# A change to a kernel

A Trainium2 kernel in raw Bass. Each change is traced through the code before it is run; then its result is given, and at the end why.

## The inputs

From the reference program:

~~~python
kernel_name = 'mk_adaln_d1_jaxref_r4_26d60f'
~~~

The reference program's inputs, by name, type and shape:

~~~text
L0_attn_X: float32 [2, 1024, 512]
L0_attn_W_in: float32 [512, 1536]
L0_attn_b_in: float32 [1536]
L0_attn_W_out: float32 [512, 512]
L0_attn_b_out: float32 [512]
L0_attn_gamma: float32 [512]
L0_attn_beta: float32 [512]
L0_ffn_gate_w: float32 [512, 8]
L0_ffn_w_gate: float32 [8, 512, 352]
L0_ffn_w_up: float32 [8, 512, 352]
L0_ffn_w_down: float32 [8, 352, 512]
L0_ffn_sw_gate: float32 [512, 704]
L0_ffn_sw_up: float32 [512, 704]
L0_ffn_sw_down: float32 [704, 512]
L0_c: float32 [2, 512]
L0_wmod: float32 [512, 3072]
~~~

## The kernel

This version passes the check below. Parts that the changes do not touch are left out, as marked.

~~~python
import numpy as np
import concourse.bass as bass
from concourse import mybir
from contextlib import ExitStack
F32, F32R, I32 = mybir.dt.float32, mybir.dt.float32r, mybir.dt.int32
ALU, ACT, AX = mybir.AluOpType, mybir.ActivationFunctionType, mybir.AxisListType
P = 128
B, S, D = 2, 1024, 512
T = B * S
NT = T // P
NB = NT // B
GT = 4
GN = GT * P
NG = T // GN
DC = D // P
Q4 = P // 4
ROT = D // 2
EPS = 1e-5
E, H, HS = 8, 352, 704
SM = [min(P, HS - P * m) for m in range(-(-HS // P))]
RM = [min(P, H - P * m) for m in range(-(-H // P))]
NS, NR = len(SM), len(RM)
CT = 5
CAP = (CT - 1) * P + P // 2
CR = [min(P, CAP - P * j) for j in range(CT)]
ROUNDS = -(-T // CAP)
MORE = 2 * T // (CAP + 1)
ENTRIES = E + MORE + (E + MORE) % 2
COLS = ENTRIES * CT
# ... lines 30 to 35 stand in the diff
BY_VECTOR = ("c1", "mod", "qbias", "a0", "a1")
SLOT_A = {1: ["s1"], 2: ["sin_b"], 3: ["q0"], 4: ["q2"]}
SLOT_B = {0: ["sin_a", "cos_a"], 1: ["c1"], 2: ["cos_b"], 3: ["q1"], 4: ["q3"], 5: ["mod"], 6: ["qbias"], 9: ["a0"]}
def build(nc, X, W_in, b_in, W_out, b_out, gamma, beta, gate_w, w_gate, w_up, w_down,
          sw_gate, sw_up, sw_down, c, wmod, cos_t, sin_t, out):
# ... lines 41 to 46 left out
    with ctx:
        ctx.enter_context(nc.allow_non_contiguous_dma(reason="vectors of a few hundred values"))
        def sem(name):
            return ctx.enter_context(nc.semaphore(name))
        def region(stack):
            return lambda name, shape, dt=F32: stack.enter_context(nc.sbuf_tensor(name, shape, dt))
        sb = region(ctx)
# ... lines 54 to 60 stand in the diff
            al("xt_head", [P, NG // 2, 2 * DC * GN])
            slots = al("slots", [P, 4, 4 * D])
# ... lines 63 to 69 stand in the diff
            ksb = al("ksb", [P, 2, D])
            tq = al("tq", [P, 2, D])
# ... lines 72 to 90 left out
        bc_s = sb("bc_s", [P, B, D])
        bc_c = sb("bc_c", [P, B, D])
# ... lines 93 to 96 left out
        bc_sb, bc_cb, bc_g = bc_s, bc_gb, bc_c
# ... lines 98 to 171 left out
        with ExitStack() as routing:
# ... lines 173 to 178 left out
            both = al("both", [P, NT, E])
# ... lines 180 to 188 left out
        ewst = sb("ewst", [P, 2, NR * D])
# ... lines 190 to 193 left out
        with ExitStack() as one_hot_phase:
            al = region(one_hot_phase)
            hot_row = al("hot_row", [P, HOTS, P], F32R)
            hot_col = al("hot_col", [P, HOTS, 3, COLS], F32R)
            iota_c = al("iota_c", [P, max(P, COLS)])
# ... lines 199 to 204 stand in the diff
        early = slots[:, 0:2, :].rearrange("p s (h n) -> p (s h) n", h=2)
        rawkv = [slots[:, 2 + i, :].rearrange("p (k n) -> p k n", k=DC) for i in range(2)]
        cos, sin = slots[:, 0, 0:S], slots[:, 0, S:2 * S]
        MOD_SLOT = (2, 3, 1, 0)
        bank = [ctx.enter_context(nc.psum_tensor(f"bank{i}", [P, GN], F32)) for i in range(8)]
        T_BANKS, K_BANKS, V_BANKS, W_BANK, MISC_BANK = (0, 1), (2, 4), (3, 5), 6, 7
# ... lines 211 to 216 stand in the diff
            return bank[(6, 7, 0)[t % 3] if t < NT - GT else (6, 7)[t % 2]]
        consts, marks = sem("consts"), sem("marks")
        c_in, small_in, brow_in = sem("c_in"), sem("small_in"), sem("brow_in")
        early_in = [sem(f"early_in{k}") for k in range(DC)]
# ... lines 221 to 227 stand in the diff
        mod_rows, mod_out = sem("mod_rows"), sem("mod_out")
        ga_in, sb_in, cb_in, gb_in = sem("ga_in"), sem("sb_in"), sem("cb_in"), sem("gb_in")
# ... lines 230 to 258 left out
        s_down_mm, s_row = sem("s_down_mm"), sem("s_row")
# ... lines 260 to 262 left out
        ew_hi, ew_lo = sem("ew_hi"), sem("ew_lo")
        gi_ready, si_ready, picked_in = sem("gi_ready"), sem("si_ready"), [sem(f"picked_in{i}") for i in range(2)]
# ... lines 265 to 277 stand in the diff
            j = t % GT
            return xt[:, t // GT, part, :, j * P:(j + 1) * P]
# ... lines 280 to 283 left out
        def _(sp):
            def load_shared_in(k):
                at, full = slice(k * P, (k + 1) * P), HS - SM[-1]
                sp.dma_start(sgraw[:, k, 0:HS], sw_gate[at, :]).then_inc(sg_in[k], 16)
                sp.dma_start(sgraw[:, k, UP_LAST:UP_COL], sw_up[at, full:HS]).then_inc(sg_in[k], 16)
                sp.dma_start(sgraw[:, k, UP_COL:], sw_up[at, 0:full]).then_inc(sg_in[k], 16)
            def load_shared_down():
                full = (NS - 1) * P
                sp.dma_start(sdraw[:, 0:NS - 1, :], sw_down[0:full, :].rearrange("(k p) n -> p k n", p=P))\
                    .then_inc(sd_in, 16)
                for at in (0, SM[-1]):
                    sp.dma_start(sdraw[at:at + SM[-1], NS - 1, :], sw_down[full:HS, :]).then_inc(sd_in, 16)
            def load_x(n):
                if n >= GT:
                    sp.wait_ge(x_read, n - GT + 1)
# ... lines 299 to 305 stand in the diff
                                 src[2 * h * P:2 * (h + 1) * P, :].rearrange("(k p) n -> p k n", k=2)).then_inc(arrives, 16)
            def spread_mod(v, dst, arrives):
                sp.dma_start(dst[:, :, :], mod_d[:, v * D:(v + 1) * D].partition_broadcast(P)).then_inc(arrives, 16)
            for k in range(DC):
                sp.dma_start(early[:, k, :], wmod[k * P:(k + 1) * P, 0:2 * D]).then_inc(early_in[k], 16)
# ... lines 311 to 348 left out
            for v, part in enumerate((1, 0, 0, 1)):
                sp.dma_start(mod_d[:, v * D:(v + 1) * D], mrow[Q4 * v:Q4 * v + B, part, :]).then_inc(mod_out, 16)
# ... lines 351 to 383 left out
            def store_s(t):
                sp.wait_ge(s_row, t + 1)
# ... lines 386 to 388 left out
            def load_expert(w, par, pieces=range(3)):
                e = w if isinstance(w, int) else nc.sync.value_load(ent[0:1, bass.ds(w, 1)], min_val=0, max_val=E - 1)
                before = None if isinstance(w, int) else [sp.snap(3 * w + q - 1) for q in range(3)]
                for q in pieces:
                    slot = (par + q) % 2
# ... lines 394 to 397 left out
                    if q < 2:
                        src = (w_gate, w_up)[q][bass.ds(e, 1), :, :].rearrange("e (k p) n -> p (e k) n", p=P)
                        dst = ewst[:, slot, 0:DC * H].rearrange("p (k n) -> p k n", k=DC)
                        sp.dma_start(dst, src).then_inc(ew_in[q], 16)
                    else:
                        full = H // P
                        dst = ewst[:, slot, 0:full * D].rearrange("p (k n) -> p k n", k=full)
                        src = w_down[bass.ds(e, 1), 0:full * P, :].rearrange("e (k p) n -> p (e k) n", p=P)
                        sp.dma_start(dst, src).then_inc(ew_in[q], 16)
# ... lines 407 to 428 left out
        def _(pool):
# ... lines 430 to 498 left out
            def gather(w, par):
                pool.tensor_copy(gi[:, par, :], gidx[:, bass.ds(w * CT, CT)]).then_inc(gi_ready, 1)
                pool.wait_ge(gi_ready, w + 1)
                if not isinstance(w, int):
                    pool.wait_ge(rt_mm, CT * (w - 1))
# ... lines 504 to 510 left out
            def scatter(u, par):
                pool.tensor_copy(si[:, par, :], tab[:, bass.ds(u * CT, CT)]).then_inc(si_ready, 1)
                pool.wait_ge(si_ready, u + 1)
                for j in range(CT):
                    pool.wait_ge(y_ready, CT * u + j + 1 + 1)
                    pool.nop(nofuse=True)
                    pool.indirect_dma_start(out=out, out_offset=bass.IndirectOffsetOnAxis(ap=si[0:CR[j], par, j:j + 1], axis=0),
                                            in_=y[0:CR[j], j, :], in_offset=None, compute_op=ALU.add).then_inc(y_out, 16)
                pool.wait_ge(y_out, 16 * CT * (u + 1))
# ... lines 520 to 539 left out
        def _(act):
            def shared_in_hi(k):
                act.wait_ge(sg_in[k], 48)
                nc.scalar.activation(sgu[:, 0, k, :], sgraw[:, k, :], ACT.Copy).then_inc(sg_hi, 1)
            def shared_down_hi(half):
                act.wait_ge(sd_in, 48)
                at = slice(half * NS // 2, (half + 1) * NS // 2)
                nc.scalar.activation(sd[:, 0, at, :], sdraw[:, at, :], ACT.Copy).then_inc(sd_hi, 1)
# ... lines 548 to 552 left out
            def bias_row_hi(i):
                act.wait_ge(bias_mm, i + 1)
                nc.scalar.activation((bk, bv)[i][:, :], bank[(W_BANK, MISC_BANK)[i]][:, :], ACT.Copy).then_inc(bias_hi, 1)
# ... lines 556 to 561 left out
            def tokens_hi(t):
# ... lines 563 to 565 left out
                nc.scalar.activation(tokens(t, 0), chunked(bank[T_BANKS[t % 2]][:, :]), ACT.Copy).then_inc(t_hi, 1)
            def k_row(t):
# ... lines 568 to 570 left out
                nc.scalar.activation(ksb[:, t % 2, :], bank[K_BANKS[t % 2]][:, :], ACT.Copy).then_inc(k_copied, 1)
# ... lines 572 to 582 left out
            def read_misc(name):
# ... lines 584 to 590 left out
                else:
                    half = slice(0, GT) if name[-1] == "a" else slice(GT, NB)
# ... lines 593 to 598 left out
            def a_rows(b):
                act.wait_ge(w_mm, NB * (b + 1))
                nc.scalar.activation(arow[:, b, :], bank[W_BANK][:, b * ROT:(b + 1) * ROT], ACT.Copy).then_inc(arow_ready, 1)
            def scaled_q(b, k):
# ... lines 603 to 608 left out
                nc.scalar.activation(swq[:, 0, k, :], wqT[:, k, :], ACT.Copy, scale=a_col[:, b, k:k + 1]).then_inc(swq_hi, 1)
            act.wait_ge(c_in, 16 * B)
            nc.scalar.activation(scT[:, :, :], cT[:, :, :], ACT.Silu)
            nc.scalar.activation(scw[:, :, :, :], cT[:, :, :].unsqueeze(3).to_broadcast([P, DC, B, Q4 // B]),
                                 ACT.Silu).then_inc(sc_ready, 1)
            act.wait_ge(first_mm, 1)
            nc.scalar.activation(mrow[:, 0, :], bank[MISC_BANK][:, :], ACT.Copy).then_inc(first_row, 1)
            act.wait_ge(spread_mm, 1)
            nc.scalar.activation(bc_s[:, 0, :], bank[K_BANKS[0]][:, :], ACT.Copy).then_inc(s0_ready, 1)
# ... lines 618 to 627 left out
            for t in range(NT):
# ... lines 629 to 643 left out
                if t in (7, 8):
                    act.wait_ge(wo_in, 32)
                    for k in (2 * (t - 7), 2 * (t - 7) + 1):
                        nc.scalar.activation(wo[:, 0, k, :], rawo[:, k, :], ACT.Copy).then_inc(wo_hi, 1)
# ... lines 648 to 656 left out
            def m_block_hi(b, i):
                act.wait_ge(m32_ready, DC * b + i + 1)
                nc.scalar.activation(mw[:, b, 0, i, :], m32[:, i, :], ACT.Copy).then_inc(m_hi, 1)
# ... lines 660 to 664 left out
            def tokens2_hi(t):
# ... lines 666 to 673 left out
                nc.scalar.activation(tokens(t, 0), src, ACT.Copy).then_inc(t2_hi, 1)
            def read_parts(g):
# ... lines 676 to 678 left out
                nc.scalar.activation(turned, bank[PART_BANK][:, 0:P], ACT.Copy).then_inc(parts_read, 1)
            def s_silu_of(g, m):
# ... lines 681 to 687 left out
                nc.scalar.activation(gbuf[n % 3][0:r, :], bank[gate_banks(g, m)[0]][0:r, :], ACT.Silu).then_inc(s_silu, 1)
            def s_hi_of(g, m):
# ... lines 690 to 694 left out
                nc.scalar.activation(gtS[0:r, m, 0, :], gbuf[n % 3][0:r, :], ACT.Copy).then_inc(s_hi, 1)
# ... lines 696 to 700 left out
            nc.scalar.activation(bh[:, :], junk[:, :], ACT.Copy).then_inc(bh_hi, 1)
# ... lines 702 to 720 left out
            def shared(g):
# ... lines 722 to 729 left out
                s_hi_of(g, NS - 1)
                if not g:
# ... lines 732 to 748 stand in the diff
                    act.wait_ge(rt_mm, CT * w + s + 1)
                    src = bank[RT_BANKS[(par + s) % 2]]
                    if s < DC:
                        nc.scalar.activation(ht[par][:, 0, s, 0:GN], src[:, :], ACT.Copy).then_inc(rt_hi, 1)
                    else:
                        nc.scalar.activation(ht[par][:, 0, :, GN:CAP], chunked(src[:, :])[:, :, 0:CR[-1]],
                                             ACT.Copy).then_inc(rt_hi, 1)
            def select_gb(u, par, j):
                if j == 0:
                    act.wait_ge(wc_ready, u + 1)
# ... lines 759 to 773 stand in the diff
                    act.wait_ge(down_mm, CT * u + 1)
                nc.scalar.activation(gtR[0:r, 0, m, half * HALF:(half + 1) * HALF], gbuf[c % 3][0:r, 0:HALF],
                                     ACT.Copy)\
                    .then_inc(r_hi, 1)
# ... lines 778 to 789 left out
            picked_hi(0, 0, range(CT))
# ... lines 791 to 795 left out
            nc.scalar.preload_act_table(ACT.Silu)
            def pair(first, last):
                for par in range(2):
# ... lines 799 to 806 stand in the diff
                        for j in GB_AT[c]:
# ... lines 808 to 810 left out
                    r_hi_of(u, par, 2 * NR - 1)
                    if ahead:
                        picked_hi(u + 1, 1 - par, ROWS_AT[2 * NR - 1])
# ... lines 814 to 819 left out
        def _(dve):
# ... lines 821 to 825 left out
            def shared_in_lo(k):
                dve.wait_ge(sg_hi, k + 1)
                dve.tensor_tensor(sgu[:, 1, k, :], sgraw[:, k, :], sgu[:, 0, k, :].bitcast(F32), ALU.subtract)\
                    .then_inc(sg_lo, 1)
            def shared_down_lo(half):
                dve.wait_ge(sd_hi, half + 1)
                at = slice(half * NS // 2, (half + 1) * NS // 2)
                dve.tensor_tensor(sd[:, 1, at, :], sdraw[:, at, :], sd[:, 0, at, :].bitcast(F32), ALU.subtract)\
# ... lines 834 to 861 left out
            def tokens_lo(t):
                dve.wait_ge(t_hi, t + 1)
                dve.tensor_tensor(tokens(t, 1), chunked(bank[T_BANKS[t % 2]][:, :]), tokens(t, 0).bitcast(F32),
                                  ALU.subtract).then_inc(t_lo, 1)
            def weights_lo(i, chunks=range(DC)):
                for k in chunks:
                    dve.wait_ge(w_hi, DC * i + k + 1)
                    dve.scalar_tensor_tensor(wkv[:, 1, i, k, :], rawkv[i][:, k, :], gb_col[:, 0, k:k + 1],
                                             wkv[:, 0, i, k, :].bitcast(F32), ALU.mult, ALU.subtract).then_inc(w_lo, 1)
            def bias_rows(i):
                dve.wait_ge(bias_hi, i + 1)
                dve.scalar_tensor_tensor((bk, bv)[i][:, :], (bk, bv)[i][:, :].bitcast(F32), nodd[:, :],
                                         bank[(W_BANK, MISC_BANK)[i]][:, :], ALU.mult, ALU.add).then_inc(bias_ready, 1)
# ... lines 875 to 895 left out
            def read_misc(name):
                src = bank[MISC_BANK]
                dve.wait_ge(misc_mm, MISC.index(name) + 1)
                if name == "c1":
                    dve.tensor_scalar_add(bc_c[:, 1, :], src[:, :], 1.0).then_inc(misc_read, 1)
                elif name == "qbias":
                    dve.wait_ge(bias_in, 32)
                    dve.tensor_tensor(q_col[:, 0, :], src[:, 0:DC], b_col[:, :], ALU.add).then_inc(misc_read, 1)
# ... lines 904 to 911 left out
                else:
                    value, gate = mrow[:, 0, :], mrow[:, 1, :]
# ... lines 914 to 924 left out
            def scaled_q_lo(b, k):
                dve.wait_ge(swq_hi, DC * b + k + 1)
                dve.scalar_tensor_tensor(swq[:, 1, k, :], wqT[:, k, :], a_col[:, b, k:k + 1],
                                         swq[:, 0, k, :].bitcast(F32), ALU.mult, ALU.subtract).then_inc(swq_lo, 1)
# ... lines 929 to 984 left out
            def y_bias(b):
                at = slice(0, P) if b == 0 else slice(Q4, 2 * Q4)
# ... lines 987 to 991 left out
            def y_bias_rows():
                dve.wait_ge(bh_hi, 1)
                dve.scalar_tensor_tensor(bh[:, :], bh[:, :].bitcast(F32), nodd[:, :], junk[:, :],
                                         ALU.mult, ALU.add).then_inc(bh_ready, 1)
            def residual_part(t):
                n, b = NT + t, t // NB
                dve.wait_ge(xh_ready, t + 1)
                dve.scalar_tensor_tensor(u[:, t % 2, :], bc_g[:, b, :], std1[:, t:t + 1], xring[:, n % GT, :],
                                         ALU.add, ALU.mult).then_inc(x_read, 1)
            def second_rows(t):
# ... lines 1002 to 1006 left out
                dve.scalar_tensor_tensor(rows[:, j, :], u[:, t % 2, :], mv1[:, t, 0:1], bank[Y_BANKS[t % 2]][:, :],
                                         ALU.add, ALU.add).then_inc(x2_ready, 1)
                dve.wait_ge(x2_ready, t + 1)
                statistics(rows[:, j, :], mv2[:, t, :], ve[:, 2, t:t + 1], ve3_ready)
            def ffn_rows(t):
# ... lines 1012 to 1018 left out
                dve.scalar_tensor_tensor(hx[:, j, :], hx[:, j, :], rs[:, 2, t:t + 1], bc_sb[:, b, :],
                                         ALU.mult, ALU.add).then_inc(h2_ready, 1)
            def tokens2_lo(t):
                dve.wait_ge(t2_hi, t + 1)
                dve.tensor_tensor(tokens(t, 1), chunked(bank[T2_BANKS[t % 2]][:, :]), tokens(t, 0).bitcast(F32),
                                  ALU.subtract).then_inc(t2_lo, 1)
            def s_mul_of(g, m):
# ... lines 1026 to 1028 left out
                up = bank[gate_banks(g, m)[0]][r:P, :] if r == P // 2 else bank[gate_banks(g, m)[1]][0:r, :]
                dve.tensor_tensor(gbuf[n % 3][0:r, :], gbuf[n % 3][0:r, :], up, ALU.mult)\
                    .then_inc(s_mul, 1)
            def s_lo_of(g, m):
# ... lines 1033 to 1035 left out
                to = gtS[:, m, 1, :] if r == P else gtS[r:P, m, 0, :]
# ... lines 1037 to 1048 left out
            for b in range(B):
                last = dve.tensor_tensor(bc_g[:, b, :], bc_c[:, b, :], bc_ga[:, b, :], ALU.mult)
# ... lines 1051 to 1078 left out
            def one_hots(first, n):
                for i in range(first, min(first + n, PAIRS)):
                    k, t, at = i // NT, i % NT, i % HOTS
                    if i >= HOTS:
                        dve.wait_ge(hot_mm, i - HOTS + 1)
                    col = sl[:, k, t, :]
# ... lines 1085 to 1108 left out
            def shared_rows(g, tiles=range(GT)):
                b = g // (NG // B)
                for j in tiles:
# ... lines 1112 to 1115 left out
                    dve.tensor_tensor(xrow[:, t % 2, :], xrow[:, t % 2, :], srow[:, t % 2, :], ALU.add).then_inc(s_row, 1)
# ... lines 1117 to 1131 left out
            def second_score():
                top(1)
                dve.tensor_tensor(both[:, :, :], oh[:, 0, :, :], oh[:, 1, :, :], ALU.add).then_inc(both_ready, 1)
# ... lines 1135 to 1140 left out
            def slot_counts():
# ... lines 1142 to 1147 left out
                step, at = 1, 1
                while step < NT:
# ... lines 1150 to 1152 left out
                    at, step = 3 - at, 2 * step
                assert at == 1
            def slot_entries():
# ... lines 1156 to 1160 left out
                while step < E:
                    to = 2 if was == 1 else 1
# ... lines 1163 to 1177 left out
                dve.tensor_scalar(loops[:, 1:2], cntf[:, 1:2], 2.0, E - 2.0, ALU.mult, ALU.add).then_inc(loops_ready, 1)
            def slots():
# ... lines 1180 to 1192 left out
                for r in range(2, ROUNDS):
                    link(dve.scalar_tensor_tensor(flat(rd), flat(rr), float(CAP * r), flat(rd), ALU.is_ge, ALU.add))
                link(dve.scalar_tensor_tensor(flat(rr), flat(rd), -float(CAP), flat(rr), ALU.mult, ALU.add))
                link(dve.tensor_single_scalar(flat(qq), flat(rr), float(P), ALU.is_ge))
                for r in range(2, CT):
                    link(dve.scalar_tensor_tensor(flat(qq), flat(rr), float(P * r), flat(qq), ALU.is_ge, ALU.add))
                link(dve.scalar_tensor_tensor(flat(rr), flat(qq), -float(P), flat(rr), ALU.mult, ALU.add))
                link(dve.tensor_scalar(flat(sl), flat(ix), float(CT), float(E * CT), ALU.mult, ALU.add))
                link(dve.tensor_tensor(flat(rd), flat(rd), flat(ahead), ALU.add))
                link(dve.scalar_tensor_tensor(flat(sl), flat(rd), float(CT), flat(sl), ALU.mult, ALU.add))
                link(dve.tensor_tensor(flat(sl), flat(sl), flat(qq), ALU.add))
                link(dve.tensor_copy(flat(wt_hi), flat(wt)))
                dve.tensor_tensor(flat(wt_lo), flat(wt), flat(wt_hi).bitcast(F32), ALU.subtract).then_inc(slots_ready, 1)
                dve.wait_ge(slots_ready, 1)
            def columns():
# ... lines 1208 to 1212 left out
                link(dve.tensor_tensor(wf, wf, src[:, 2, :], ALU.add))
                link(dve.scalar_tensor_tensor(w01[:, 0, :], idf[:, :], 0.0, tab[:, :], ALU.is_equal, ALU.mult))
                link(dve.tensor_tensor(idf[:, :], idf[:, :], w01[:, 0, :], ALU.add))
                link(dve.tensor_scalar_add(idf[:, :], idf[:, :], -1.0))
                dve.tensor_copy(tab[:, :], idf[:, :])
                dve.tensor_scalar_min(gidx[:, :], idf[:, :], float(T - 1))
                link(dve.scalar_tensor_tensor(w01[:, 0, :], idf[:, :], float(S), wf, ALU.is_lt, ALU.mult))
# ... lines 1220 to 1235 stand in the diff
                    dve.wait_ge(rt_hi, CT * w + s + 1)
                    src = bank[RT_BANKS[(par + s) % 2]][:, :]
                    at = (slice(s, s + 1), slice(0, GN)) if s < DC else (slice(0, DC), slice(GN, CAP))
                    src = src.rearrange("p (k t) -> p k t", k=1) if s < DC else chunked(src)[:, :, 0:CR[-1]]
                    dve.tensor_tensor(ht[par][:, 1, at[0], at[1]], src, ht[par][:, 0, at[0], at[1]].bitcast(F32),
                                      ALU.subtract).then_inc(rt_lo, 1)
            def turn_columns(w, par):
                dve.tensor_copy(wc[:, par, :, :], w01[:, :, bass.ds(w * CT, CT)]).then_inc(wc_ready, 1)
            def select_gb(u, par, j):
# ... lines 1245 to 1258 stand in the diff
                    .then_inc(r_lo, 1)
            def expert_rows(u, j, par):
                dve.wait_ge(down_mm, CT * u + j + 1 + 1)
                dve.wait_ge(gsel_ready, CT * u + j + 1)
# ... lines 1263 to 1265 left out
                dve.tensor_tensor(y[0:r, j, :], bank[DOWN_BANKS[(par + j) % 2]][0:r, :], gsel[0:r, j, :], ALU.mult)\
                    .then_inc(y_ready, 1)
# ... lines 1268 to 1293 left out
            for s in range(CT):
# ... lines 1295 to 1304 left out
            def pair(first, last):
                for par in range(2):
# ... lines 1307 to 1313 stand in the diff
                            expert_lo(u + 1, 1 - par, EW_AT[c])
# ... lines 1315 to 1318 left out
                    r_lo_of(u, 2 * NR - 1)
                    if ahead:
                        picked_lo(u + 1, 1 - par, ROWS_AT[2 * NR - 1])
# ... lines 1322 to 1325 left out
                    for j in range(CT):
# ... lines 1327 to 1331 left out
        def _(pe):
            def product3(dst, a, b, first, last):
                nc.tensor.matmul(dst, a[0], b[0], start=first, stop=False)
                nc.tensor.matmul(dst, a[0], b[1], start=False, stop=False)
                return nc.tensor.matmul(dst, a[1], b[0], start=False, stop=last)
# ... lines 1337 to 1346 left out
            def spread_row(to, b, i):
                at = b * Q4 // B
                return nc.tensor.matmul(bank[to][:, :], rowsel[:, at:at + 1].to_broadcast([P, P]), mrow[:, i, :],
                                        start=True, stop=True)
            def bias_row(i):
                to = bank[(W_BANK, MISC_BANK)[i]]
# ... lines 1353 to 1367 left out
            def kv_matmul(t, i):
                to = bank[(K_BANKS, V_BANKS)[i][t % 2]][:, :]
# ... lines 1370 to 1373 left out
                for k in range(DC):
                    if t == 0:
                        pe.wait_ge(w_lo, DC * i + k + 1)
                    product3(to, [tokens(t, s)[:, k, :] for s in range(2)], [wkv[:, s, i, k, :] for s in range(2)],
# ... lines 1378 to 1380 left out
                nc.tensor.matmul(to, pairs4[:, :].to_broadcast([P, P]), (bk, bv)[i][:, :], start=False, stop=True)\
                    .then_inc((k_mm, v_mm)[i], 1)
            def misc(name):
                n = MISC.index(name)
                to = bank[W_BANK if name == "cos_a" else MISC_BANK]
# ... lines 1386 to 1391 left out
                elif name[0:3] in ("sin", "cos"):
                    src = cos if name[0] == "s" else sin
                    pe.wait_ge(sincos if name[0] == "s" else sinsq, 1)
                    for j in range(GT):
                        at = (j + (GT if name[-1] == "b" else 0)) * P
                        last = nc.tensor.transpose(to[:, j * P:(j + 1) * P], src[:, at:at + P], ident[:, :])
                elif name == "qbias":
                    for m in range(DC):
                        for k in range(DC):
                            last = nc.tensor.matmul(to[:, m:m + 1], q_columns(k, m), gb_col[:, 1, k:k + 1],
                                                    start=k == 0, stop=k == DC - 1)
                elif name[0] == "q":
                    pe.wait_ge(wq_in, 32)
# ... lines 1405 to 1412 stand in the diff
                                                    slots[:, MOD_SLOT[k], v * D:(v + 1) * D],
                                                    start=k == 0, stop=k == DC - 1)
                else:
# ... lines 1416 to 1418 left out
                    for two in range(2):
                        nc.tensor.matmul(to[:, 0:2], arow[:, b, two:ROT:2], asel[:, 2 * two:2 * two + 2],
                                         start=two == 0, stop=two == 1)
                    for half in range(2):
                        last = nc.tensor.matmul(to[:, 2 + half:3 + half], arow[:, b, half * P:(half + 1) * P],
# ... lines 1424 to 1427 left out
            def weighted_sums(t):
                b, at = t // NB, t % 2
# ... lines 1430 to 1433 left out
                parts = (prod[:, at, D:], prod[:, at, ROT:D], tq[:, at, ROT:], tq[:, at, 0:ROT])
                for k, part in enumerate(parts):
                    last = nc.tensor.matmul(quarter(bank[W_BANK], k)[:, b * ROT:(b + 1) * ROT],
                                            wtok[:, t:t + 1].to_broadcast([P, Q4]), part,
# ... lines 1438 to 1488 left out
            def shared_gate_up(g, chunks=range(NS)):
                for m in chunks:
# ... lines 1491 to 1501 left out
                    gate, up = gate_banks(g, m)
# ... lines 1503 to 1523 left out
            def shared_down(g, pairs=range(GT // 2)):
                for pair in pairs:
                    for chunks in (range(NS - 1), range(NS - 1, NS)):
                        for j in (2 * pair, 2 * pair + 1):
                            t = GT * g + j
                            if chunks[0] == 0 and t >= 3:
                                pe.wait_ge(s_row, t - 2 if t < NT - GT else t - 1)
                            for m in chunks:
                                if j == 0 or m == NS - 1:
                                    pe.wait_ge(s_lo, NS * g + m + 1)
                                part = slice(j * P, (j + 1) * P)
                                if m < NS - 1:
                                    product3(s_down_bank(t)[:, :], [gtS[:, m, s, part] for s in range(2)],
                                             [sd[:, s, m, :] for s in range(2)], m == 0, False)
                                else:
                                    for s in range(2):
                                        last = nc.tensor.matmul(s_down_bank(t)[:, :], gtS[:, m, 0, part], sd[:, s, m, :],
# ... lines 1541 to 1547 left out
            def turn_rows(w, par, steps):
                for s in steps:
                    if s == 0:
                        if isinstance(w, int):
                            pe.wait_ge(cols_ready, 1)
                        pe.wait_ge(picked_in[par], 8 * CT * (w + 2 - par))
                    if not isinstance(w, int) or s >= 2:
                        pe.wait_ge(rt_lo, CT * w + s - 1)
                    for i in range(DC):
                        j, k = (i, s) if s < DC else (DC, i)
                        last = nc.tensor.transpose(bank[RT_BANKS[(par + s) % 2]][:, i * P:(i + 1) * P],
                                                   picked[par][:, j, k * P:(k + 1) * P], ident[:, :])
# ... lines 1560 to 1576 stand in the diff
            def expert_down(u, par):
                pe.wait_ge(ew_lo, 3 * u + 3)
                for j in range(CT):
                    if j == 0:
                        pe.wait_ge(r_lo, 2 * NR * u + NR + 1)
                    if j == 2:
# ... lines 1583 to 1592 stand in the diff
                if t >= 2:
# ... lines 1594 to 1596 left out
                for k in range(DC):
                    product3(to, [tokens(t, s)[:, k, :] for s in range(2)], [mw[:, b, s, k, :] for s in range(2)],
# ... lines 1599 to 1601 left out
                nc.tensor.matmul(to, pair1[:, b:b + 1].to_broadcast([P, P]), bh[:, :], start=False, stop=True)\
# ... lines 1603 to 1693 left out
~~~

## The check

Each version is built for the chip and then run in the instruction-level simulator with its race detector on. The run must end, and the outputs must be finite and agree with the reference within bounds. A version can fail by a data race, a semaphore race, a deadlock, NaN or inf, wrong values, a read of memory that it has not written, or a refusal by the build. The simulator fills memory that was never written with NaN and refuses most reads of bytes that still belong to an earlier tile.

## Change 1, to the kernel above

~~~diff
--- before.py
+++ after.py
@@ -30,6 +30,11 @@
 PAIRS = 2 * NT
 HOTS = 3
 HALF = CAP // 2
+WHOLE = H // P * P
+LAST = H - WHOLE
+EXTRA = P - LAST
+REST = LAST - EXTRA
+M_OF = (NR - 1,) + tuple(range(NR - 1))
 EW = 2 * DC * H + NR * D
 Y_CHUNKS = {8: 0, 10: 1, 12: 2, 14: 3}
 MISC = ["sin_a", "cos_a", "s1", "c1", "sin_b", "cos_b", "q0", "q1", "q2", "q3", "mod", "qbias", "a0", "a1"]
@@ -54,7 +59,7 @@
         with ExitStack() as r_phase:
             al = region(r_phase)
             picked0 = al("picked0", [P, CT, D])
-            ew0 = al("ew0", [P, 2, EW], F32R)
+            ew0 = al("ew0", [P, 2 * EW], F32R)
             ht0 = al("ht0", [P, 2, DC, CAP], F32R)
         with ExitStack() as start:
             al = region(start)
@@ -63,7 +68,7 @@
         xt = sb("xt", [P, NG, 2, DC, GN], F32R)
         with ExitStack() as r_phase:
             al = region(r_phase)
-            ew1 = al("ew1", [P, 2, EW], F32R)
+            ew1 = al("ew1", [P, 2 * EW], F32R)
             picked1 = al("picked1", [P, CT, D])
         with ExitStack() as a_phase:
             al = region(a_phase)
@@ -199,6 +204,7 @@
             id1 = al("id1", [P, NT])
         hx = sb("hx", [P, GT, D])
         gbuf = [bc_s[:, 0, :], bc_c[:, 0, :], bc_ga[:, 1, :]]
+        both_g, both_u = bc_s[:, 1, 0:HALF], bc_c[:, 1, 0:HALF]
         turned = lg[:, :, :].rearrange("p t e -> p (t e)")
         wt, rr, sl, wt_lo = [turned[:, 2 * NT * i:2 * NT * (i + 1)].rearrange("p (k t o) -> p k t o", k=2, o=1)
                              for i in range(4)]
@@ -211,6 +217,7 @@
         M_BANKS, H_BANKS = ((0, 1, 2, 3), (4, 5, 0, 1)), (7, 6)
         Y_BANKS, T2_BANKS, LG_BANK, PART_BANK = (2, 3), (6, 7), 1, 0
         GATE_BANKS, UP_BANKS, DOWN_BANKS, RT_BANKS = (2, 4), (3, 5), (6, 7), (0, 1)
+        REST_BANKS = DOWN_BANKS
         def gate_banks(g, m):
             return (GATE_BANKS[m % 2], UP_BANKS[m % 2]) if g or m >= DC else (GATE_BANKS[1], UP_BANKS[1])
         def s_down_bank(t):
@@ -221,7 +228,7 @@
         kv_in = [sem(f"kv_in{i}") for i in range(2)]
         table_in, gw_in, wq_in, wo_in = sem("table_in"), sem("gw_in"), sem("wq_in"), sem("wo_in")
         bias_in, bout_in = sem("bias_in"), sem("bout_in")
-        mod_in = [sem(f"mod_in{k}") for k in range(DC)]
+        mod_in = sem("mod_in")
         x_in = [sem(f"x_in{j}") for j in range(GT)]
         sg_in = [sem(f"sg_in{k}") for k in range(DC)]
         sd_in = sem("sd_in")
@@ -265,13 +272,23 @@
         wc_ready, gs_ready, gsel_ready = sem("wc_ready"), sem("gs_ready"), sem("gsel_ready")
         rt_mm, rt_hi, rt_lo = sem("rt_mm"), sem("rt_hi"), sem("rt_lo")
         gu_mm, r_silu, r_mul, r_hi, r_lo = sem("gu_mm"), sem("r_silu"), sem("r_mul"), sem("r_hi"), sem("r_lo")
+        r_sum, u_sum, r_both = sem("r_sum"), sem("u_sum"), sem("r_both")
         down_mm, y_ready, y_out, added = sem("down_mm"), sem("y_ready"), sem("y_out"), sem("added")
         ew, ht, picked = (ew0, ew1), (ht0, ht1), (picked0, picked1)
         TURN_AT = [(0, 0, 1), (0, NS - 1, 0), (0, NS - 1, 1), (1, 0, 2), (1, 0, 3)]
         EW_AT = {0: 0, 1: 1, 3: 2}
         ROWS_AT = [(), (0, 1), (), (2, 3), (), (4,)]
         GB_AT = [(), (), (0,), (), (1, 2), (3,), (4,)]
-        EW_PART = [(0, DC * H), (DC * H, 2 * DC * H), (2 * DC * H, EW)]
+        PACKED, EW_DOWN = 4 * DC * WHOLE, 4 * DC * H
+        def whole_columns(ew, s, q):
+            at = (2 * s + q) * DC * WHOLE
+            return ew[:, at:at + DC * WHOLE].rearrange("p (k n) -> p k n", k=DC)
+        def packed_columns(ew):
+            return ew[:, PACKED:EW_DOWN].rearrange("p (k n) -> p k n", k=DC)
+        def down_columns(ew, s, r, at, n):
+            return ew[0:r, EW_DOWN + s * NR * D + at:EW_DOWN + s * NR * D + at + n]
+        def raw_columns(slot):
+            return ewst[:, slot, 0:DC * H].rearrange("p (k n) -> p k n", k=DC)
         def tile_rows(ap, t):
             return ap[t * P:(t + 1) * P, :]
         def tokens(t, part):
@@ -299,7 +316,7 @@
                 sp.dma_start(xring[:, n % GT, :], tile_rows(X, n % NT)).then_inc(x_in[n % GT], 16)
             def load_mod(k):
                 dst = slots[:, MOD_SLOT[k], :]
-                sp.dma_start(dst, wmod[k * P:(k + 1) * P, 2 * D:6 * D]).then_inc(mod_in[k], 16)
+                sp.dma_start(dst, wmod[k * P:(k + 1) * P, 2 * D:6 * D]).then_inc(mod_in, 16)
             def load_square(dst, src, arrives):
                 for h in range(2):
                     sp.dma_start(dst[:, 2 * h:2 * h + 2, :],
@@ -732,17 +749,19 @@
                     read_parts(NG - 1)
                     shared_down_hi(1)
             def expert_hi(w, par, q):
-                lo, hi = EW_PART[q]
                 slot = (par + q) % 2
                 act.wait_ge(ew_in[q], (16 if q < 2 else 32) * (w + 1))
                 if not isinstance(w, int):
                     act.wait_ge(down_mm, CT * (w - 1) + 1)
                 if q < 2:
-                    nc.scalar.activation(ew[par][:, 0, lo:hi], ewst[:, slot, 0:hi - lo], ACT.Copy).then_inc(ew_hi, 1)
+                    raw = raw_columns(slot)
+                    nc.scalar.activation(whole_columns(ew[par], 0, q), raw[:, :, 0:WHOLE], ACT.Copy)
+                    nc.scalar.activation(packed_columns(ew[par])[:, :, q * P:q * P + LAST], raw[:, :, WHOLE:H], ACT.Copy)\
+                        .then_inc(ew_hi, 1)
                     return
                 full = H // P * D
-                nc.scalar.activation(ew[par][:, 0, lo:lo + full], ewst[:, slot, 0:full], ACT.Copy)
-                nc.scalar.activation(ew[par][0:RM[-1], 0, lo + full:hi], ewst[0:RM[-1], slot, full:NR * D], ACT.Copy)\
+                nc.scalar.activation(down_columns(ew[par], 0, P, 0, full), ewst[:, slot, 0:full], ACT.Copy)
+                nc.scalar.activation(down_columns(ew[par], 0, RM[-1], full, D), ewst[0:RM[-1], slot, full:NR * D], ACT.Copy)\
                     .then_inc(ew_hi, 1)
             def picked_hi(w, par, steps):
                 for s in steps:
@@ -759,15 +778,24 @@
                     act.wait_ge(y_ready, CT * u + 1)
                 nc.scalar.activation(gsel[:, j, :], bc_gb[:, 1, :], ACT.Copy, scale=wc[:, par, 1, j:j + 1])\
                     .then_inc(gs_ready, 1)
+            def r_both_of(u, c):
+                act.wait_ge(gu_mm, 2 * NR * u + c + 1)
+                act.wait_ge(r_mul, 2 * NR * u + max(c - 2, 0) + 1)
+                for dst, banks in ((both_g, GATE_BANKS), (both_u, UP_BANKS)):
+                    nc.scalar.activation(dst, bank[banks[c % 2]][:, 0:HALF], ACT.Copy).then_inc(r_both, 1)
             def r_silu_of(u, par, c):
-                half, m = divmod(c, NR)
+                half, m = c // NR, M_OF[c % NR]
                 r = RM[m]
-                act.wait_ge(gu_mm, 2 * NR * u + c + 1)
-                act.wait_ge(r_lo, 2 * NR * u + max(c - 2, 0) + 1)
-                nc.scalar.activation(gbuf[c % 3][0:r, 0:HALF], bank[GATE_BANKS[c % 2]][0:r, 0:HALF], ACT.Silu)\
-                    .then_inc(r_silu, 1)
+                gate = bank[GATE_BANKS[c % 2]][0:r, 0:HALF]
+                if m == NR - 1:
+                    act.wait_ge(r_sum, 2 * u + half + 1)
+                    gate = gbuf[c % 3][0:r, 0:HALF]
+                else:
+                    act.wait_ge(gu_mm, 2 * NR * u + c + 1)
+                    act.wait_ge(r_lo, 2 * NR * u + max(c - 2, 0) + 1)
+                nc.scalar.activation(gbuf[c % 3][0:r, 0:HALF], gate, ACT.Silu).then_inc(r_silu, 1)
             def r_hi_of(u, par, c):
-                half, m = divmod(c, NR)
+                half, m = c // NR, M_OF[c % NR]
                 r = RM[m]
                 act.wait_ge(r_mul, 2 * NR * u + c + 1 + 1)
                 if c == 0:
@@ -799,8 +827,12 @@
                     u = first + par
                     ahead = not (last and par)
                     for c in range(2 * NR):
+                        if M_OF[c % NR] == NR - 1:
+                            r_both_of(u, c)
+                            if c:
+                                r_hi_of(u, par, c - 1)
                         r_silu_of(u, par, c)
-                        if c:
+                        if c and M_OF[c % NR] < NR - 1:
                             r_hi_of(u, par, c - 1)
                         if ahead and c in EW_AT:
                             expert_hi(u + 1, 1 - par, EW_AT[c])
@@ -1220,16 +1252,22 @@
                 link(dve.scalar_tensor_tensor(wf, idf[:, :], float(S), wf, ALU.is_ge, ALU.mult))
                 dve.drain().then_inc(cols_ready, 1)
             def expert_lo(w, par, q):
-                lo, hi = EW_PART[q]
                 slot = (par + q) % 2
                 dve.wait_ge(ew_hi, 3 * w + q + 1)
-                parts = [(P, lo, hi, 0)]
-                if q == 2:
+                if q < 2:
+                    raw, packed = raw_columns(slot), packed_columns(ew[par])
+                    dve.tensor_tensor(whole_columns(ew[par], 1, q), raw[:, :, 0:WHOLE],
+                                      whole_columns(ew[par], 0, q).bitcast(F32), ALU.subtract)
+                    dve.tensor_tensor(packed[:, :, q * P + LAST:(q + 1) * P], raw[:, :, H - EXTRA:H],
+                                      packed[:, :, q * P + REST:q * P + LAST].bitcast(F32), ALU.subtract)
+                    last = dve.tensor_tensor(packed[:, :, 2 * P + q * REST:2 * P + (q + 1) * REST],
+                                             raw[:, :, WHOLE:WHOLE + REST],
+                                             packed[:, :, q * P:q * P + REST].bitcast(F32), ALU.subtract)
+                else:
                     full = H // P * D
-                    parts = [(P, lo, lo + full, 0), (RM[-1], lo + full, hi, full)]
-                for r, a, z, at in parts:
-                    last = dve.tensor_tensor(ew[par][0:r, 1, a:z], ewst[0:r, slot, at:at + z - a],
-                                             ew[par][0:r, 0, a:z].bitcast(F32), ALU.subtract)
+                    for r, at, n in ((P, 0, full), (RM[-1], full, D)):
+                        last = dve.tensor_tensor(down_columns(ew[par], 1, r, at, n), ewst[0:r, slot, at:at + n],
+                                                 down_columns(ew[par], 0, r, at, n).bitcast(F32), ALU.subtract)
                 last.then_inc(ew_lo, 1)
             def picked_lo(w, par, steps):
                 for s in steps:
@@ -1245,14 +1283,26 @@
                 dve.wait_ge(gs_ready, CT * u + j + 1)
                 dve.scalar_tensor_tensor(gsel[:, j, :], bc_gb[:, 0, :], wc[:, par, 0, j:j + 1], gsel[:, j, :],
                                          ALU.mult, ALU.add).then_inc(gsel_ready, 1)
-            def r_mul_of(u, c):
-                half, m = divmod(c, NR)
+            def summed(dst, both, at, par, c):
+                rest = bank[REST_BANKS[(par + c // NR) % 2]]
+                dve.tensor_tensor(dst[0:REST, 0:HALF], both[0:REST, 0:HALF], rest[at:at + REST, 0:HALF], ALU.add)
+                return dve.tensor_tensor(dst[REST:LAST, 0:HALF], both[REST:LAST, 0:HALF], both[LAST:P, 0:HALF], ALU.add)
+            def r_mul_of(u, c, par):
+                half, m = c // NR, M_OF[c % NR]
                 r = RM[m]
+                up = bank[UP_BANKS[c % 2]]
+                if m == NR - 1:
+                    dve.wait_ge(r_both, 4 * u + 2 * half + 1)
+                    summed(gbuf[c % 3], both_g, 0, par, c).then_inc(r_sum, 1)
+                    dve.wait_ge(r_both, 4 * u + 2 * half + 2)
+                    up = both_u
+                    summed(up, up, REST, par, c).then_inc(u_sum, 1)
+                    dve.wait_ge(u_sum, 2 * u + half + 1)
                 dve.wait_ge(r_silu, 2 * NR * u + c + 1)
-                dve.tensor_tensor(gbuf[c % 3][0:r, 0:HALF], gbuf[c % 3][0:r, 0:HALF], bank[UP_BANKS[c % 2]][0:r, 0:HALF], ALU.mult)\
+                dve.tensor_tensor(gbuf[c % 3][0:r, 0:HALF], gbuf[c % 3][0:r, 0:HALF], up[0:r, 0:HALF], ALU.mult)\
                     .then_inc(r_mul, 1)
             def r_lo_of(u, c):
-                half, m = divmod(c, NR)
+                half, m = c // NR, M_OF[c % NR]
                 r, at = RM[m], slice(half * HALF, (half + 1) * HALF)
                 dve.wait_ge(r_hi, 2 * NR * u + c + 1)
                 dve.tensor_tensor(gtR[0:r, 1, m, at], gbuf[c % 3][0:r, 0:HALF], gtR[0:r, 0, m, at].bitcast(F32), ALU.subtract)\
@@ -1307,7 +1357,7 @@
                     u = first + par
                     ahead = not (last and par)
                     for c in range(2 * NR):
-                        r_mul_of(u, c)
+                        r_mul_of(u, c, par)
                         if c:
                             r_lo_of(u, c - 1)
                         if ahead and c in EW_AT:
@@ -1405,8 +1455,7 @@
                     for k in range(DC):
                         last = nc.tensor.transpose(to[:, k * P:(k + 1) * P], q_columns(k, int(name[1])), ident[:, :])
                 elif name == "mod":
-                    for k in range(DC):
-                        pe.wait_ge(mod_in[k], 16)
+                    pe.wait_ge(mod_in, 16 * DC)
                     for k in range(DC):
                         for v in range(4):
                             last = nc.tensor.matmul(to[Q4 * v:Q4 * v + B, :], scT[:, k, :],
@@ -1560,17 +1609,34 @@
                     last.then_inc(rt_mm, 1)
             def expert_gate_up(u, par, ahead=True):
                 for c in range(2 * NR):
-                    half, m = divmod(c, NR)
+                    half, m = c // NR, M_OF[c % NR]
                     r, at = RM[m], slice(half * HALF, (half + 1) * HALF)
                     if c == 0:
                         pe.wait_ge(rt_lo, CT * u + CT)
                         pe.wait_ge(ew_lo, 3 * u + 2)
-                    pe.wait_ge(r_mul, 2 * NR * u + max(c - 1, 0) + 1)
-                    for i, to in enumerate((GATE_BANKS, UP_BANKS)):
+                    if c > 1 and M_OF[c % NR - 2] == NR - 1:
+                        pe.wait_ge(r_both, 4 * u + 2 * half + 2)
+                    else:
+                        pe.wait_ge(r_mul, 2 * NR * u + max(c - 1, 0) + 1)
+                    tok = [ht[par][:, s, :, at] for s in range(2)]
+                    if m == NR - 1:
+                        packed = packed_columns(ew[par])
+                        for i, to in enumerate((GATE_BANKS, UP_BANKS)):
+                            for k in range(DC):
+                                for part in ((0, 1), (1, 0))[k > 0]:
+                                    n = r if part else P
+                                    nc.tensor.matmul(bank[to[c % 2]][0:n, 0:HALF], packed[:, k, i * P:i * P + n], tok[part][:, k, :],
+                                                     start=k == 0 and not part, stop=k == DC - 1 and not part)
+                        pe.wait_ge(s_row, NT)
                         for k in range(DC):
-                            col = (i * DC + k) * H + m * P
-                            last = product3(bank[to[c % 2]][0:r, 0:HALF], [ew[par][:, s, col:col + r] for s in range(2)],
-                                            [ht[par][:, s, k, at] for s in range(2)], k == 0, k == DC - 1)
+                            last = nc.tensor.matmul(bank[REST_BANKS[(par + half) % 2]][:, 0:HALF], packed[:, k, 2 * P:3 * P],
+                                                    tok[0][:, k, :], start=k == 0, stop=k == DC - 1)
+                    else:
+                        for i, to in enumerate((GATE_BANKS, UP_BANKS)):
+                            for k in range(DC):
+                                last = product3(bank[to[c % 2]][0:r, 0:HALF],
+                                                [whole_columns(ew[par], s, i)[:, k, m * P:m * P + r] for s in range(2)],
+                                                [tok[s][:, k, :] for s in range(2)], k == 0, k == DC - 1)
                     last.then_inc(gu_mm, 1)
                     if ahead:
                         turn_rows(u + 1, 1 - par, ROWS_AT[c])
@@ -1583,10 +1649,10 @@
                         pe.wait_ge(r_lo, 2 * NR * (u + 1) + 1)
                     pe.wait_ge(y_ready, CT * u + max(j - 1, 0) + 1)
                     for m in range(NR):
-                        r, col = RM[m], 2 * DC * H + m * D
+                        r = RM[m]
                         last = product3(bank[DOWN_BANKS[(par + j) % 2]][0:CR[j], :],
                                         [gtR[0:r, s, m, j * P:j * P + CR[j]] for s in range(2)],
-                                        [ew[par][0:r, s, col:col + D] for s in range(2)], m == 0, m == NR - 1)
+                                        [down_columns(ew[par], s, r, m * D, D) for s in range(2)], m == 0, m == NR - 1)
                     last.then_inc(down_mm, 1)
             def y_matmul(t):
                 b, to = t // NB, bank[Y_BANKS[t % 2]][:, :]
~~~

### Trace

1. Hunks in order.
 - Constants: H = 352 gives WHOLE 256, LAST 96, EXTRA 32, REST 64, M_OF (2, 0, 1); RM is (128, 128, 96) and HALF is 288.
 - `ew0`, `ew1`: flat [P, 2*EW], same bytes.
 - New views `both_g`, `both_u` on row 1 of `bc_s` and `bc_c`.
 - REST_BANKS = DOWN_BANKS = banks 6 and 7.
 - `mod_in`: four semaphores become one. New semaphores `r_sum`, `u_sum`, `r_both`.
 - EW_PART becomes `whole_columns`, `packed_columns`, `down_columns`, `raw_columns`.
 - `load_mod` increments the one semaphore.
 - ACT: `expert_hi` split, new `r_both_of`, `r_silu_of` reads `gbuf` for the last chunk, `r_hi_of` order changed.
 - DVE: `expert_lo` split, new `summed`, `r_mul_of` takes `par`.
 - PE: one wait for `mod_in`, packed products, a third product into banks 6/7, `expert_down` addressing.

2. Layout of `ew`. EW = 2816 + 1536 = 4352, so 8704 columns. `whole_columns` uses (2s+q)*1024, filling 0 to 4096. PACKED is 4096 and EW_DOWN is 5632, so packed has 1536 = 4*384 columns. Down uses 5632 + s*1536, ending at 8704. Nothing overlaps or leaves the tensor.

3. Are packed columns written before use? `expert_hi` for q=0 writes 0:96, and q=1 writes 128:224, from raw 256:352. `expert_lo` writes q*128+96 to (q+1)*128 from `raw[:, :, H - EXTRA:H]` (320:352) minus hi columns 64:96, which match. It writes 256+64q to 320+64q from raw 256:320 minus hi 0:64, which match. All 384 columns are filled before `ew_lo` reaches 3u+2, the count PE waits for.

4. Arithmetic of the packed product. For k=0 the parts are (0,1): 128 output rows with start, then 96 rows accumulating. For k=1 to 3 they are (1,0), and stop falls on the 128-row one. Rows 0:96 hold hi*hi plus hi*lo; rows 96:128 hold the low weights of columns 64:96 times hi tokens. The third product puts gate's low part for columns 0:64 on rows 0:64 and up's on rows 64:128. `summed` adds with `at` 0 and REST = 64, so the three terms match. The values would be right.

5. `mod_in`: four DMAs add 64 and PE waits for `16 * DC` = 64. Only the full total is awaited, so partial increments cannot satisfy it early. This one holds.

6. Gate and up banks. At c=2, `M_OF[0]` is 2, so the wait is r_both >= 4u+2, meaning both copies of c=0's banks are done. At c=3, `M_OF[-2]` is 0 and the wait is r_mul >= 6u+3, with base 1 as in `r_hi_of`, so c=1 is multiplied. At c=4, `M_OF[-1]` is 1 and r_mul >= 6u+4 covers c=2. At c=5 it is r_both >= 4u+4. Each reuse is held.

7. `both_g` and `both_u` reuse. `r_both_of` at c=0 waits r_mul >= 6u+1, all products of the previous u; at c=3 it waits 6u+2, the product of c=0. `summed` of the previous use comes before that product on DVE. The adaLN row 1 of `bc_s` was last read by DVE in `ffn_rows`, ahead of `rt_lo`, which gates `gu_mm`. That reuse is ordered.

8. Could the new order deadlock? For c=3, ACT does `r_both_of(3)`, `r_hi_of(2)`, `r_silu_of(3)`. DVE does the sums of 3, then waits for silu 3, and `r_lo_of(2)` after. `r_hi_of(2)` needs only r_mul for c=2, already issued. There is no cycle.

9. Legality of the operands in `summed`. First add: `both[0:REST]` in SBUF starting at 0, `rest[at:at + REST]` in PSUM at 0 or 64, one PSUM input. That is one SBUF tensor input, so no pairing rule applies. Second add:
 `dve.tensor_tensor(dst[REST:LAST, 0:HALF], both[REST:LAST, 0:HALF], both[LAST:P, 0:HALF], ALU.add)`
 With `both = both_g = bc_s[:, 1, 0:HALF]`, the inputs are SBUF partitions 64:96 and 96:128. Both are SBUF tensor inputs, with start partitions 64 and 96, quadrants 2 and 3. The Trainium skill's VectorE page says that the compiler back end compares the start partitions of SBUF inputs of `tensor_tensor` and refuses the instruction with NCC_IBIR297 when they differ. It also calls such an instruction the first half of a possible hang. The call for `both_u` has the same shape: `summed(up, up, REST, par, c)` reads `bc_c` at 64 and 96. Both are traced unconditionally for c=0 and c=3 of every expert.

10. Does any other printed line escape this? `s_mul_of` pairs `gbuf[0:r]` with a PSUM slice `[r:P]`, one SBUF input. The new `expert_lo` inputs all start at partition 0. Only the second add of `summed` breaks the rule.

11. Banks 6/7 across experts. `expert_down(u, par)` writes bank index (par+3)%2 for j=3. At j=4 it waits y_ready >= 5u+4, base 1, so rows 0 to 2 are read and row 3 is not yet covered. The next expert's c=0 has par' = 1-par and writes `REST_BANKS[par']`, the bank of j=3. The printed waits before it are rt_lo, ew_lo, r_mul >= 6(u+1)+1 and `s_row` NT. On DVE, `r_mul` and `r_lo` of c=5 and, as printed, `picked_lo` stand before the loop `for j in range(CT)`, apparently the one that runs `expert_rows`. Nothing printed orders `expert_rows(u, 3)` before this matmul. The body of that loop and PE's pair loop are left out, so this stands as a probable race in the simulator.

12. Half 1's product at c=3 goes to the bank of the previous j=4. Its r_mul wait >= 6u+3 needs DVE work of the new expert, which follows the previous rows. `expert_down` j=1 overwrites it after r_lo >= 6u+4, and `r_lo_of(u, 2)` is issued on DVE after the sums of c=3. That side is ordered.

13. Weighing. The values and most waits are sound. Two faults stand: the add with SBUF inputs at partitions 64 and 96, certain at build, and the unheld write into the down bank, found only at run. The build is met first, so the forecast is a refusal by the build, with the data race as the fallback.

Verdict before the run: the build refuses it (chance of passing: 6 in 100).

### Result

The version failed with a data race.

~~~text
RaceCondition: Single-core race (core 0)
WRITE(bc_s) without proper synchronization with prior op READ(bc_s) which is DVE instruction #735, but this WRITE is only synchronized with DVE instructions through #734.
Prior Instruction I-3538 : DVE TensorTensor wait:S[r_hi]>=R[DVE_tmp_3519] out=[dt.float32r@gtR_set+2880:[[3456, 96], [1, 288]]] in=[dt.float32@bc_s_set:[[1024, 96], [1, 288]], dt.float32@gtR_set+1152:[[3456, 96], [1, 288]]] op=AluOpType.subtract  update:S[r_lo]++1
Current Instruction I-3570 : DVE TensorTensor wait:S[r_both]>=R[DVE_tmp_3567] out=[dt.float32@bc_s_set:[[1024, 64], [1, 288]]] in=[dt.float32@bc_s_set+512:[[1024, 64], [1, 288]], dt.float32@bank7_set:[[512, 64], [1, 288]]] op=AluOpType.add 
~~~

## Trying a fix

The prior read is `r_lo_of(u, 0)`: 96 rows of `gbuf[0]`, output column 2880 = 1728 + 2 * 576. The current write is the first add of `summed` at c = 3, also into `gbuf[0]`. DVE issues `r_mul_of(1)`, #734, then `r_lo_of(0)`, #735. PE's `r_mul` wait for chunk 3 covers only #734, and `r_both` passes that on. The old `r_silu_of` waited for `r_lo` before overwriting the buffer; the change made DVE the first writer without that wait. DVE needs it before `summed`, because a wait in `r_silu_of` comes too late. The second add is covered too. Step 11's unheld write has the same shape: PE's third product can overwrite a down bank before `expert_rows` reads it, likely reached later, so it gets a `y_ready` wait.

~~~diff
--- before.py
+++ after.py
@@ -1293,4 +1293,5 @@
                 up = bank[UP_BANKS[c % 2]]
                 if m == NR - 1:
+                    dve.wait_ge(r_lo, 2 * NR * u + max(c - 2, 0) + 1)
                     dve.wait_ge(r_both, 4 * u + 2 * half + 1)
                     summed(gbuf[c % 3], both_g, 0, par, c).then_inc(r_sum, 1)
@@ -1629,4 +1630,5 @@
                                                      start=k == 0 and not part, stop=k == DC - 1 and not part)
                         pe.wait_ge(s_row, NT)
+                        pe.wait_ge(y_ready, CT * u + 1)
                         for k in range(DC):
                             last = nc.tensor.matmul(bank[REST_BANKS[(par + half) % 2]][:, 0:HALF], packed[:, k, 2 * P:3 * P],
~~~

At c = 3 the count 6u + 2 includes `r_lo_of(u, 0)`, issued two chunks earlier; at c = 0 the count 6u + 1 covers the previous expert, so DVE cannot wait for its own future work. The `y_ready` count equals that of `expert_down` at j = 0 and covers all five previous rows. The risk is a left-out line that makes those rows depend on the new expert's first chunk, or another fault hidden behind the first. Chance of passing: 77 in 100.

The patched version passed the check.

The run confirms that the named race is gone and that the two waits together pass; it was not run on a chip. The `r_lo` wait cures that fault. The `y_ready` wait was not tested alone, and its need rests on left-out lines. At c = 0 it also awaits row 4, though the bank about to be written last held row 3, so there it is stricter than that bank needs.

## Why change 1 failed

The check's rule comes from the message: a DVE overwrite needs a wait or an explicit drain that covers the earlier read, even where both stand on that one engine.

Before change 1, ACT made the first write to the `gbuf` slot, after `act.wait_ge(r_lo, 2 * NR * u + max(c - 2, 0) + 1)`.

The VectorE queue is strict FIFO by the Trainium skill, and r_mul(2) and r_lo(1) lie between read and write, so on a chip this pair is likely harmless; not run.

The trace in hindsight. Step 7 checked reuse of `both_g` and `both_u`, but no step checked the new destination `gbuf[c % 3]`. Step 8 noted that `r_lo_of(2)` follows the sums of 3, yet never asked which wait covers `r_lo_of(0)`. The diff shows the `r_lo` wait confined to the `else` branch of `r_silu_of`.

Step 9 took a build refusal from the page, and step 13 called it certain. The page does state NCC_IBIR297 and a possible hang for SBUF inputs in different quadrants, but this build was not refused, and the patched version keeps the adds at partitions 64 and 96. The page gives the refusal to the compiler back end, and this check's build did not make it; neither run shows what a chip would do. Step 13 ranked on that error.

Step 11's second fault is supported by the printed lines: the last wait shown, `y_ready` ≥ 5u+4, covers rows 0 to 2, not j = 3. The patched version waits for `y_ready` ≥ 5(u+1)+1 in the next expert. No message names that pair, and left-out lines could order it; if none does, it could overwrite or collide in PSUM on a chip.

Step 12's order holds.

To carry over. When the first write of a rotating buffer moves to another engine, list every last reader of that slot and find the wait on the new writer's path that covers each one; here the product's count did not cover the low-part subtraction.
